# PSUM placement and reuse waits of the node-row transposes and table units in the prologue, with the point where the window bases are spread

A Trainium2 kernel in raw Bass, reviewed for correctness before it was run.

## The reference

~~~python
import numpy as np
import jax
import jax.numpy as jnp
def _softmax(x, axis=-1):
    return jax.nn.softmax(x, axis=axis)
def _gelu(x):
    return jax.nn.gelu(x, approximate=True)
def _silu(x):
    return jax.nn.silu(x)
def _sigmoid(x):
    return jax.nn.sigmoid(x)
def _layernorm(x, axis=-1, eps=1e-05):
    m = jnp.mean(x, axis=axis, keepdims=True)
    v = jnp.var(x, axis=axis, keepdims=True)
    return (x - m) / jnp.sqrt(v + eps)
def _scatter_add(tgt, idx, src, axis=0):
    return tgt.at[idx].add(src)
def _segment_sum(src, seg, n):
    return jax.ops.segment_sum(src, seg, n)
kernel_name = 'mk_gnn_preln_d1_gnn_r32_e89b06'
def setup_inputs(seed: int=0):
    np.random.seed(seed)
    _w = jnp.asarray
    def _rec_inputs():
        import jax
        import jax.numpy as jnp
        _gk = jax.random.key(seed)
        x = -0.000202 + 1 * jax.random.normal(jax.random.fold_in(_gk, 1), (3125, 128), jnp.float32)
        _s = jax.random.randint(jax.random.fold_in(_gk, 2), (50000,), 0, 3125, jnp.int32)
        _d = jax.random.randint(jax.random.fold_in(_gk, 3), (50000,), 0, 3125, jnp.int32)
        _loop = jnp.arange(3125, dtype=jnp.int32)
        src = jnp.concatenate([_s, _d, _loop])
        dst = jnp.concatenate([_d, _s, _loop])
        _o = jnp.argsort(dst, stable=True)
        src = src[_o]
        dst = dst[_o]
        edge_attr_64 = 0.000189758 + 1.00013 * jax.random.normal(jax.random.fold_in(_gk, 11), (103125, 64), jnp.float32)
        return (x, src, dst, edge_attr_64)
    x, src, dst, edge_attr_64 = _rec_inputs()
    def _L0_gnn_setup():
        import jax, jax.numpy as jnp
        import numpy as np
        N_NODES = 50000
        N_EDGES = 25000
        F_NODE = 128
        F_EDGE = 64
        Z_DIM = 2 * F_NODE + F_EDGE
        BN_EPS = 1e-05
        def _params(key):
            ks = jax.random.split(key, 16)
            s = 1.0 / np.sqrt(Z_DIM)
            p = {}
            for li, k4 in zip((1, 2), (ks[:8], ks[8:])):
                p[f'Wf{li}'] = jax.random.uniform(k4[0], (Z_DIM, F_NODE), jnp.float32, -s, s)
                p[f'bf{li}'] = jax.random.uniform(k4[1], (F_NODE,), jnp.float32, -s, s)
                p[f'Ws{li}'] = jax.random.uniform(k4[2], (Z_DIM, F_NODE), jnp.float32, -s, s)
                p[f'bs{li}'] = jax.random.uniform(k4[3], (F_NODE,), jnp.float32, -s, s)
                p[f'gamma{li}'] = jnp.ones((F_NODE,), jnp.float32)
                p[f'beta{li}'] = jnp.zeros((F_NODE,), jnp.float32)
                p[f'rmean{li}'] = jax.random.normal(k4[4], (F_NODE,), jnp.float32) * 0.1
                p[f'rvar{li}'] = jax.random.uniform(k4[5], (F_NODE,), jnp.float32, 0.5, 1.5)
            return p
        def _cgconv(x, src, dst, edge_attr, Wf, bf, Ws, bs, gamma, beta, rmean, rvar):
            z = jnp.concatenate([x[dst], x[src], edge_attr], axis=-1)
            msg = jax.nn.sigmoid(z @ Wf + bf) * jax.nn.softplus(z @ Ws + bs)
            n = x.shape[0]
            summed = jax.ops.segment_sum(msg, dst, num_segments=n)
            cnt = jax.ops.segment_sum(jnp.ones((dst.shape[0],), x.dtype), dst, num_segments=n)
            out = summed / jnp.maximum(cnt, 1.0)[:, None]
            out = (out - rmean) * jax.lax.rsqrt(rvar + BN_EPS) * gamma + beta
            return out + x
        key = jax.random.key(seed)
        k1, k2, k3, kp = jax.random.split(key, 4)
        inp = {'x': jax.random.normal(k1, (N_NODES, F_NODE), jnp.float32), 'edge_index': jax.random.randint(k2, (2, N_EDGES), 0, N_NODES, jnp.int64), 'edge_attr': jax.random.normal(k3, (N_EDGES, F_EDGE), jnp.float32)}
        inp.update(_params(kp))
        return inp
    _L0_gnn_all = _L0_gnn_setup()
    _L0_gnn_in = {k: v for k, v in _L0_gnn_all.items() if k in ('Wf1', 'bf1', 'Ws1', 'bs1', 'gamma1', 'beta1', 'rmean1', 'rvar1', 'Wf2', 'bf2', 'Ws2', 'bs2', 'gamma2', 'beta2', 'rmean2', 'rvar2')}
    del _L0_gnn_all
    return {'x': x, 'src': src, 'dst': dst, 'edge_attr_64': edge_attr_64, 'L0_gnn_Wf1': _L0_gnn_in['Wf1'], 'L0_gnn_bf1': _L0_gnn_in['bf1'], 'L0_gnn_Ws1': _L0_gnn_in['Ws1'], 'L0_gnn_bs1': _L0_gnn_in['bs1'], 'L0_gnn_gamma1': _L0_gnn_in['gamma1'], 'L0_gnn_beta1': _L0_gnn_in['beta1'], 'L0_gnn_rmean1': _L0_gnn_in['rmean1'], 'L0_gnn_rvar1': _L0_gnn_in['rvar1'], 'L0_gnn_Wf2': _L0_gnn_in['Wf2'], 'L0_gnn_bf2': _L0_gnn_in['bf2'], 'L0_gnn_Ws2': _L0_gnn_in['Ws2'], 'L0_gnn_bs2': _L0_gnn_in['bs2'], 'L0_gnn_gamma2': _L0_gnn_in['gamma2'], 'L0_gnn_beta2': _L0_gnn_in['beta2'], 'L0_gnn_rmean2': _L0_gnn_in['rmean2'], 'L0_gnn_rvar2': _L0_gnn_in['rvar2']}
def reference(x, src, dst, edge_attr_64, L0_gnn_Wf1, L0_gnn_bf1, L0_gnn_Ws1, L0_gnn_bs1, L0_gnn_gamma1, L0_gnn_beta1, L0_gnn_rmean1, L0_gnn_rvar1, L0_gnn_Wf2, L0_gnn_bf2, L0_gnn_Ws2, L0_gnn_bs2, L0_gnn_gamma2, L0_gnn_beta2, L0_gnn_rmean2, L0_gnn_rvar2):
    import jax
    import jax.numpy as jnp
    def _L0_gnn_ref(x, edge_index, edge_attr, Wf1, bf1, Ws1, bs1, gamma1, beta1, rmean1, rvar1, Wf2, bf2, Ws2, bs2, gamma2, beta2, rmean2, rvar2):
        import jax, jax.numpy as jnp
        import numpy as np
        N_NODES = 50000
        N_EDGES = 25000
        F_NODE = 128
        F_EDGE = 64
        Z_DIM = 2 * F_NODE + F_EDGE
        BN_EPS = 1e-05
        def _params(key):
            ks = jax.random.split(key, 16)
            s = 1.0 / np.sqrt(Z_DIM)
            p = {}
            for li, k4 in zip((1, 2), (ks[:8], ks[8:])):
                p[f'Wf{li}'] = jax.random.uniform(k4[0], (Z_DIM, F_NODE), jnp.float32, -s, s)
                p[f'bf{li}'] = jax.random.uniform(k4[1], (F_NODE,), jnp.float32, -s, s)
                p[f'Ws{li}'] = jax.random.uniform(k4[2], (Z_DIM, F_NODE), jnp.float32, -s, s)
                p[f'bs{li}'] = jax.random.uniform(k4[3], (F_NODE,), jnp.float32, -s, s)
                p[f'gamma{li}'] = jnp.ones((F_NODE,), jnp.float32)
                p[f'beta{li}'] = jnp.zeros((F_NODE,), jnp.float32)
                p[f'rmean{li}'] = jax.random.normal(k4[4], (F_NODE,), jnp.float32) * 0.1
                p[f'rvar{li}'] = jax.random.uniform(k4[5], (F_NODE,), jnp.float32, 0.5, 1.5)
            return p
        def _cgconv(x, src, dst, edge_attr, Wf, bf, Ws, bs, gamma, beta, rmean, rvar):
            z = jnp.concatenate([x[dst], x[src], edge_attr], axis=-1)
            msg = jax.nn.sigmoid(z @ Wf + bf) * jax.nn.softplus(z @ Ws + bs)
            n = x.shape[0]
            summed = jax.ops.segment_sum(msg, dst, num_segments=n)
            cnt = jax.ops.segment_sum(jnp.ones((dst.shape[0],), x.dtype), dst, num_segments=n)
            out = summed / jnp.maximum(cnt, 1.0)[:, None]
            out = (out - rmean) * jax.lax.rsqrt(rvar + BN_EPS) * gamma + beta
            return out + x
        src, dst = (edge_index[0], edge_index[1])
        x = _cgconv(x, src, dst, edge_attr, Wf1, bf1, Ws1, bs1, gamma1, beta1, rmean1, rvar1)
        x = _cgconv(x, src, dst, edge_attr, Wf2, bf2, Ws2, bs2, gamma2, beta2, rmean2, rvar2)
        return x
    edge_index = jnp.stack([src, dst])
    h = jnp.maximum(_layernorm(x, axis=-1), 0.0)
    x = x + _L0_gnn_ref(h, edge_index, edge_attr_64, L0_gnn_Wf1, L0_gnn_bf1, L0_gnn_Ws1, L0_gnn_bs1, L0_gnn_gamma1, L0_gnn_beta1, L0_gnn_rmean1, L0_gnn_rvar1, L0_gnn_Wf2, L0_gnn_bf2, L0_gnn_Ws2, L0_gnn_bs2, L0_gnn_gamma2, L0_gnn_beta2, L0_gnn_rmean2, L0_gnn_rvar2)
    return x
_drawn_inputs = setup_inputs
def setup_inputs(seed=0):
    import zlib
    import numpy as np
    out = dict(_drawn_inputs(seed))
    spreads = {'L0_gnn_gamma1': (1.0, 0.2),
     'L0_gnn_beta1': (0.0, 0.1),
     'L0_gnn_gamma2': (1.0, 0.2),
     'L0_gnn_beta2': (0.0, 0.1)}
    factors = {'edge_attr_64': 4.733,
     'L0_gnn_bf1': 8.0,
     'L0_gnn_bs1': 8.0,
     'L0_gnn_bf2': 8.0,
     'L0_gnn_bs2': 8.0}
    for name, (base, spread) in spreads.items():
        noise = np.random.default_rng([zlib.crc32(name.encode()), seed]).standard_normal(out[name].shape)
        drawn = base * np.exp(spread * noise) if base else spread * noise
        out[name] = jnp.asarray(drawn.astype(out[name].dtype))
    for name, factor in factors.items():
        out[name] = (out[name] * factor).astype(out[name].dtype)
    return out
~~~

## The kernel before

This version passed the check below.

Parts that the change does not touch are left out, as marked.

~~~python
from contextlib import ExitStack
import concourse.bass as bass
from concourse import mybir
F32 = mybir.dt.float32
BF16 = mybir.dt.bfloat16
I32 = mybir.dt.int32
ALU = mybir.AluOpType
ACT = mybir.ActivationFunctionType
AX_X = mybir.AxisListType.X
P = 128
WINDOW = 64
GROUP = 8
QUAD = 4
QUADS = GROUP // QUAD
UNIT = 5
BANK = 512
EPS = 1e-5
LAYERS = 2
def edge_groups(edges):
    return -(-edges // (P * GROUP))
def padded_nodes(nodes):
    return -(-(nodes + WINDOW + 1) // (P * UNIT)) * P * UNIT
def cgconv_kernel(nc, nodes, edges, x_rows, x_cols, src_cols, dst_cols, dst_row, edge_feats, w_src, w_dst,
                  w_edge, bias, params, out):
    F = x_rows.shape[1]
    FE = edge_feats.shape[0]
    C = 2 * F
    NODES = x_rows.shape[0]
    BLOCKS = NODES // P
    UNITS = BLOCKS // UNIT
    UCOLS = UNIT * P
    GROUPS = dst_cols.shape[1] // GROUP
    TILES = GROUPS * GROUP
    QN = GROUPS * QUADS
    GE = GROUP * P
    PAIRS = (GROUPS - 3) // 2
    SPAN = 2 * WINDOW
    WIDE = 3 * WINDOW
    PARTS = [(0, P), (P, WIDE - P)]
    QC = QUAD * C
    CHUNKS = [(c, min(BANK, NODES - c)) for c in range(0, NODES, BANK)]
    NCH = len(CHUNKS)
    assert F == P and FE + WINDOW == P and GROUPS > 11 and GROUPS % 2 == 1 and SPAN == P
    source_table = [nc.dram_tensor(f"source_table{l}", (NODES, C), F32).ap() for l in range(LAYERS)]
    target_table = [nc.dram_tensor(f"target_table{l}", (NODES, C), F32).ap() for l in range(LAYERS)]
    with ExitStack() as ctx:
        def sb(name, shape, dt=F32):
            return ctx.enter_context(nc.sbuf_tensor(name, shape, dt))
        def sem(name):
            return ctx.enter_context(nc.semaphore(name))
# ... lines 51 to 103 left out
        soft = sb("soft", [P, 4, QC])
        message = sb("message", [P, 4, QUAD * F])
        onehot = sb("onehot", [P, 2, GROUP * WINDOW])
        slot_i = sb("slot_i", [P, 2], I32)
        all_onehot = rows[:, :, :].rearrange("p b f -> p (b f)")
        node_ids = residual
        mean_all = z[:, :, :].rearrange("p s c -> p (s c)")
        ps = ctx.enter_context(nc.psum_tensor("ps", [P, 8 * BANK], F32))
        Z_AT = [0, QC]
        SUM_AT = [4 * BANK, 5 * BANK]
        CNT_AT = 6 * BANK
        TURNED_AT = SUM_AT[0] + 2 * WINDOW
        INVERSE_AT = 6 * BANK
        WIDE_TURNED_AT = INVERSE_AT + WIDE
        COUNT_AT = [at + WINDOW for at in SUM_AT]
        TABLE_AT = 7 * BANK
        WIDE_AT = [TABLE_AT, 0]
        UNIT_AT = [0, 3 * BANK]
        WARM_UP = 20
        x_landed = [sem(f"x_landed{u}") for u in range(UNITS)]
        xT_landed = sem("xT_landed")
        targets_landed = sem("targets_landed")
        source_weights_landed = sem("source_weights_landed")
        weights_landed = sem("weights_landed")
        params_landed = sem("params_landed")
        filled = sem("filled")
        constants_ready = sem("constants_ready")
        stats_ready = sem("stats_ready")
        moments_ready = sem("moments_ready")
        deviation_ready = sem("deviation_ready")
        rstd_ready = sem("rstd_ready")
        normed = sem("normed")
        weights_ready = sem("weights_ready")
        spread_done = sem("spread_done")
        affine_step = sem("affine_step")
        base_step = sem("base_step")
        base_row_ready = sem("base_row_ready")
# ... lines 141 to 184 left out
        g_rows = sem("g_rows")
        g_z = sem("g_z")
        g_dve = sem("g_dve")
        g_act = sem("g_act")
        g_chunk = sem("g_chunk")
        g_added = sem("g_added")
        residual_ready = sem("residual_ready")
        update_half = sem("update_half")
        nodes_updated = sem("nodes_updated")
        cleared = sem("cleared")
        out_stored = sem("out_stored")
        block = ctx.enter_context(nc.Block())
        PLAN = [("t", 0, 0)]
        for u in range(1, UNITS):
            PLAN += [("t", 0, u), ("s", 0, u - 1)]
        PLAN += [("s", 0, UNITS - 1)] + [("d", 0, u) for u in range(UNITS)]
        for l in range(1, LAYERS):
            PLAN += [(kind, l, u) for kind in "sd" for u in range(UNITS)]
        def takes(eng_kind, item):
            return sum((k == "d") == (eng_kind == "dve") for k, *_ in PLAN[:PLAN.index(item) + 1])
        TABLES_LAG = 8
        EARLY = 10
        assert EARLY * WINDOW <= UCOLS and EARLY > TABLES_LAG and UNITS > 1
        OUTPUT_LAG = 7
        LAYER_PAIRS = PAIRS + 1
        ALL_STORED = 32 * PAIRS + 64
        USES = [-(-GROUPS // 2), GROUPS // 2]
        def landings(layer, q, i):
            return i + (layer * USES[q] + 1)
        LAST_GROUP = GROUPS - 1
        SPARE = TILES - -(-edges // P)
        LAST_SLOT = 2 * (LAST_GROUP % 2) + 1
        assert SPARE < QUAD
        def rows_value(layer, q, h, i):
            value = landings(layer, q, i) * 16 * QUAD
            if 2 * q + h == LAST_SLOT:
                last = isinstance(i, int) and 2 * i + q == LAST_GROUP
                value = value - 16 * SPARE * (layer + last)
            return value
        def table_unit(table, u):
            return table[u * UCOLS:(u + 1) * UCOLS, :].rearrange("(k p) c -> p k c", p=P)
        def wait_taken(eng, item):
            kind = "dve" if item[0] == "d" else "act"
            eng.wait_ge(dve_took if kind == "dve" else act_took, takes(kind, item))
        def stage_total(layer, s):
            return 16 * (layer + 1) * len(range(s, UNITS, 2))
        def stage(table, u):
            ring = gathered if table == 0 else z
            flat = ring[:, :, :].rearrange("p s c -> p (s c)")
            at = 4 * QC - (1 + u % 2) * UNIT * C
            return flat[:, at:at + UNIT * C].rearrange("p (k c) -> p k c", c=C)
        def stage_wait(eng, layer, table, u):
            before = layer * len(range(u % 2, UNITS, 2)) + u // 2
            if before:
                eng.wait_ge(stage_stored[table][u % 2], 16 * before)
        def run_groups(eng, step, peel):
            last = peel + (GROUPS - 1 - peel) // 2 * 2
# ... lines 242 to 248 left out
        def is_sorted(eng):
            eng.wait_ge(flag_ready, 1)
            return eng.value_load(sorted_flag[0:1, 0:1], min_val=0, max_val=1)
        @block.sync
        def _(sp):
            for u in range(UNITS):
                sp.dma_start(rows[:, u * UNIT:(u + 1) * UNIT, :],
                             x_rows[u * UCOLS:(u + 1) * UCOLS, :].rearrange("(k p) f -> p k f", p=P))\
# ... lines 257 to 267 left out
            def store_table(layer, table, dram):
                for u in range(UNITS):
                    store_unit(layer, table, dram, u)
            def load_edges(layer, g, q, i):
                if isinstance(g, int) and g < 2:
                    if layer:
                        sp.wait_ge(z_ready, layer * QN)
                        for s in range(4):
                            sp.wait_ge(rows_landed[s], rows_value(layer - 1, s // 2, s % 2, USES[s // 2] - 1))
                else:
                    sp.wait_ge(z_ready, layer * QN + (g - 1) * QUADS)
                    sp.sem_inc(loads_open, 1)
# ... lines 280 to 293 left out
            def group_loads(layer):
                def step(g, q, i):
# ... lines 296 to 299 left out
                    if not (layer == 0 and isinstance(g, int) and g < 2):
                        load_window(layer, g, q)
                return step
            def target_in_dram(layer):
                for s in range(2):
# ... lines 305 to 308 left out
            def general_loads(layer):
                with sp.Fori(0, TILES) as t:
                    T = t + layer * TILES
# ... lines 312 to 353 left out
            def group_traffic(layer):
# ... lines 355 to 363 left out
                def finish():
                    if layer == 0:
                        for pair in range((GROUPS + 1 - TABLES_LAG) // 2, PAIRS):
                            store_pair(pair)
                        store_wide()
                    else:
                        for pair in range((GROUPS - OUTPUT_LAG) // 2, PAIRS):
                            store_output(pair)
                        store_wide_output()
                return step, finish
            sp.dma_start(xT[:, :], x_cols).then_inc(xT_landed, 16)
            sp.wait_ge(targets_landed, 16)
            store_table(0, 0, source_table[0])
            flag = is_sorted(sp)
            with sp.If(flag == 1):
                load_edges(0, 0, 0, 0)
                load_edges(0, 1, 1, 0)
                for u in range(UNITS):
                    store_unit(0, 1, target_table[0], u)
                    if u == 1:
# ... lines 384 to 396 left out
            with sp.Else():
                for layer in range(LAYERS):
# ... lines 399 to 401 left out
                    general_loads(layer)
                for u in range(UNITS):
                    sp.wait_ge(nodes_updated, UNITS * (LAYERS - 1) + u + 1)
                    sp.dma_start(out[:, u * UCOLS:(u + 1) * UCOLS], hT[:, u * UCOLS:(u + 1) * UCOLS])\
                        .then_inc(out_stored, 16)
                sp.wait_ge(out_stored, 16 * UNITS)
        @block.gpsimd
        def _(pool):
# ... lines 410 to 428 left out
            def gathers(layer):
                def step(g, q, i):
                    pool.wait_ge(src_landed[q], 16 * landings(layer, q, i))
                    for h in range(QUADS):
# ... lines 433 to 438 left out
                        for k in range(QUAD - SPARE * last):
                            t = h * QUAD + k
                            pool.indirect_dma_start(
                                out=gathered[:, slot, k * C:(k + 1) * C], out_offset=None,
                                in_=source_table[layer][0:nodes, :],
                                in_offset=bass.IndirectOffsetOnAxis(ap=src_i[:, q, t:t + 1], axis=0))\
                                .then_inc(rows_landed[slot], 16)
                return step
            def general_gathers(layer):
                with pool.Fori(0, TILES) as t:
                    T = t + layer * TILES
                    pool.wait_ge(g_loaded, (T + 1) * 48)
                    pool.sem_inc(g_open, 1)
                    for k, table in enumerate((source_table, target_table)):
                        pool.indirect_dma_start(
                            out=gathered[:, 0, k * C:(k + 1) * C], out_offset=None, in_=table[layer],
                            in_offset=bass.IndirectOffsetOnAxis(ap=slot_i[:, k:k + 1], axis=0))\
                            .then_inc(g_rows, 16)
# ... lines 457 to 464 left out
                        pool.wait_ge(pair_stored, ALL_STORED)
                    run_groups(pool, gathers(layer), 2)
            with pool.Else():
                for layer in range(LAYERS):
                    if layer:
                        pool.wait_ge(update_half, layer * UNITS)
                        nc.gpsimd.memset(sums[:, :], 0.0).then_inc(cleared, 1)
                        source_stored(layer)
                    general_gathers(layer)
        @block.scalar
        def _(act):
            act.dma_start(par[:, :, :], params).then_inc(params_landed, 16)
            act.dma_start(wsrc[:, :, :], w_src.rearrange("l p c -> p l c")).then_inc(source_weights_landed, 16)
            act.wait_ge(params_landed, 16)
            act.wait_ge(constants_ready, 1)
            nc.scalar.activation(spread[:, :], par[:, :, 3], ACT.Sqrt, bias=eps[:, 0:1]).then_inc(spread_done, 1)
            def take_rows(u):
                act.wait_ge(unit_made, PLAN.index(("t", 0, u)) + 1)
                at = UNIT_AT[PLAN.index(("t", 0, u)) % 2]
                nc.scalar.activation(hT[:, u * UCOLS:(u + 1) * UCOLS], ps[:, at:at + UCOLS], ACT.Relu)\
                    .then_inc(act_took, 1)
            def take_deviation(u):
                act.wait_ge(moments_ready, (u + 1) * UNIT)
                blocks = slice(u * UNIT, (u + 1) * UNIT)
                nc.scalar.activation(deviation[:, blocks], moments[:, blocks, 1], ACT.Sqrt, bias=eps[:, 0:1])\
                    .then_inc(deviation_ready, 1)
            def take_source(layer, u):
                i = PLAN.index(("s", layer, u))
                act.wait_ge(unit_made, i + 1)
                stage_wait(act, layer, 0, u)
                at = UNIT_AT[i % 2]
                nc.scalar.activation(stage(0, u), ps[:, at:at + UNIT * C].rearrange("p (k c) -> p k c", c=C),
                                     ACT.Copy).then_inc(act_took, 1)
            def softplus_gates(layer):
                def gate(n, s):
                    act.wait_ge(soft_ready, n + 1)
                    half = soft[:, s, :].rearrange("p (t c) -> p t c", c=C)[:, :, 0:F]
                    nc.scalar.activation(half, half, ACT.Exp, scale=-1.0).then_inc(gates_ready, 1)
                def step(g, q, i):
                    if layer == 0 and q == 1 and not (isinstance(g, int) and g < 5):
                        take_inverse(i - 2)
                    for h in range(QUADS):
                        n = g * QUADS + h + layer * QN
                        s = 2 * q + h
                        act.wait_ge(z_added, n + 1)
                        if not (isinstance(n, int) and n < 4):
                            act.wait_ge(messages_ready, n - 3)
                        nc.scalar.activation(soft[:, s, :], z[:, s, :], ACT.Abs).then_inc(act_step, 1)
                        act.wait_ge(act_step, 2 * n + 1)
# ... lines 514 to 522 left out
                def finish():
# ... lines 524 to 526 left out
                    if layer == 0:
                        take_pair(PAIRS - 1)
                        take_inverse(PAIRS)
                        take_wide()
                return step, finish
            def general_softplus(layer):
                with act.Fori(0, TILES) as t:
                    T = t + layer * TILES
# ... lines 535 to 542 left out
            def take_inverse(pair):
# ... lines 544 to 549 left out
                act.sem_inc(takes_open, 1)
                size = WIDE if isinstance(pair, int) and pair == PAIRS else SPAN
                first = act.value_load(pair_first[0:1, bass.ds(pair, 1)], min_val=0, max_val=NODES - size)
                nc.scalar.activation(inverse[:, bass.ds(first, size)], ps[:, INVERSE_AT:INVERSE_AT + size], ACT.Copy)\
# ... lines 554 to 566 left out
            AHEAD = min(3, UNITS)
            for u in range(UNITS):
                take_deviation(u)
                if u >= AHEAD:
                    take_rows(u - AHEAD)
            nc.scalar.preload_act_table_set("natural_log_exp_and_others")
            for kind, l, u in PLAN:
                if l == 0 and kind == "t" and u >= UNITS - AHEAD:
                    take_rows(u)
                elif l == 0 and kind == "s":
                    take_source(0, u)
            flag = is_sorted(act)
# ... lines 579 to 583 left out
            with act.Else():
                for layer in range(LAYERS):
                    if layer:
                        for u in range(UNITS):
                            take_source(layer, u)
                    general_softplus(layer)
        @block.vector
        def _(dve):
# ... lines 592 to 606 left out
            row_moments(0)
            for u in range(1, UNITS):
                row_moments(u)
                norm_rows(u - 1)
                if u == 1:
                    dve.wait_ge(source_weights_landed, 16)
                    nc.vector.tensor_scalar(wsrc[:, :, 0:F], wsrc[:, :, 0:F], -1.0, None, ALU.mult)\
                        .then_inc(weights_ready, 1)
            norm_rows(UNITS - 1)
            dve.wait_ge(targets_landed, 16)
            nc.vector.tensor_copy(dst_f[:, :], dst_i[:, :]).then_inc(base_step, 1)
# ... lines 618 to 621 left out
            dve.wait_ge(constants_ready, 7)
            nc.vector.tensor_scalar(window_ids[:, :], base[:, :], part_id[:, 0:1], None, ALU.add)\
                .then_inc(base_step, 1)
            nc.vector.tensor_tensor(dst_rel[:, :].rearrange("p (g t) -> p g t", t=GROUP),
# ... lines 626 to 628 left out
            nc.vector.tensor_scalar(pair_first[0:1, 0:PAIRS], base_row[0:1, 1:2 * PAIRS:2],
                                    float(NODES - SPAN), None, ALU.min).then_inc(base_step, 1)
            nc.vector.tensor_scalar(pair_first[0:1, PAIRS:PAIRS + 1], base_row[0:1, 2 * PAIRS + 1:2 * PAIRS + 2],
                                    float(NODES - WIDE), None, ALU.min).then_inc(base_step, 1)
            dve.wait_ge(base_step, 6)
            nc.vector.tensor_scalar(in_window[:, :], dst_rel[:, :], 0.0, None, ALU.is_ge).then_inc(base_step, 1)
            dve.wait_ge(base_step, 7)
            nc.vector.scalar_tensor_tensor(out=in_window[:, :], in0=dst_rel[:, :], scalar=float(WINDOW - 1),
# ... lines 637 to 642 left out
            dve.wait_ge(base_step, 9)
            nc.vector.tensor_scalar(gaps_bad[:, :], gaps[:, :], float(WINDOW), None, ALU.is_gt)\
                .then_inc(base_step, 1)
            dve.wait_ge(base_step, 11)
# ... lines 647 to 653 left out
            dve.wait_ge(in_window_summed, 1)
            nc.vector.tensor_scalar(sorted_flag[0:1, 0:1], ps[0:1, TABLE_AT + GROUPS:TABLE_AT + GROUPS + 1], float(edges), None,
                                    ALU.is_equal).then_inc(flag_ready, 1)
            dve.wait_ge(weights_landed, 16 * 4)
            for ap in (wdst[:, :, 0:F], biasb[:, :, 0:F]):
                nc.vector.tensor_scalar(ap, ap, -1.0, None, ALU.mult).then_inc(weights_ready, 1)
            edge_gate = right[WINDOW:P, :, :, :].rearrange("p l s c -> p (l s) c")[:, :, 0:F]
            nc.vector.tensor_scalar(edge_gate, edge_gate, -1.0, None, ALU.mult).then_inc(weights_ready, 1)
            dve.wait_ge(weights_ready, 4)
            def batch_norms():
                dve.wait_ge(spread_done, 1)
                nc.vector.reciprocal(scale[:, :], spread[:, :]).then_inc(affine_step, 1)
                dve.wait_ge(affine_step, 1)
                nc.vector.tensor_tensor(scale[:, :], scale[:, :], par[:, :, 0], ALU.mult).then_inc(affine_step, 1)
                dve.wait_ge(affine_step, 2)
                nc.vector.tensor_tensor(meanscale[:, :], scale[:, :], par[:, :, 2], ALU.mult).then_inc(affine_step, 1)
                dve.wait_ge(affine_step, 3)
                nc.vector.tensor_tensor(shift[:, :], par[:, :, 1], meanscale[:, :], ALU.subtract)\
                    .then_inc(affine_step, 1)
                dve.wait_ge(affine_step, 4)
            def take_target(layer):
                for u in range(UNITS):
                    i = PLAN.index(("d", layer, u))
                    dve.wait_ge(unit_made, i + 1)
                    stage_wait(dve, layer, 1, u)
                    at = UNIT_AT[i % 2]
                    nc.vector.tensor_tensor(stage(1, u),
                                            ps[:, at:at + UNIT * C].rearrange("p (k c) -> p k c", c=C),
                                            biasb[:, layer, :].unsqueeze(1).broadcast_to([P, UNIT, C]),
                                            ALU.add).then_inc(dve_took, 1)
            def messages(layer):
                def spread_targets(g, q, i):
                    dve.wait_ge(dst_landed[q], 16 * landings(layer, q, i))
                    if not (isinstance(g, int) and g < 2):
                        dve.wait_ge(z_ready, (g - 1) * QUADS + layer * QN)
                    nc.vector.tensor_scalar(left[0:WINDOW, q, :], dst_b[:, q, :],
                                            window_ids[0:WINDOW, bass.ds(g, 1)], None, ALU.is_equal)\
                        .then_inc(spread_ready, 1)
                def add_rows(n, k, s):
                    if layer == 0 and isinstance(n, int) and n in (1, 2):
                        dve.wait_ge(stage_stored[1][n % 2], stage_total(0, n % 2))
                    dve.wait_ge(z_ready, n + 1)
                    dve.wait_ge(rows_landed[s], k)
                    at = Z_AT[s % 2]
                    nc.vector.tensor_tensor(z[:, s, :], ps[:, at:at + QC], gathered[:, s, :], ALU.add)\
                        .then_inc(z_added, 1)
                def softplus(n, s):
                    dve.wait_ge(logs_ready, n + 1)
                    nc.vector.scalar_tensor_tensor(out=soft[:, s, :], in0=z[:, s, :], scalar=0.0,
                                                   in1=soft[:, s, :], op0=ALU.max, op1=ALU.add)\
                        .then_inc(soft_ready, 1)
                def product(n, s, early):
# ... lines 706 to 724 left out
                def add_sums(g, q, win, means):
                    dve.wait_ge(quads_summed, (g + 1) * QUADS + layer * QN)
                    if isinstance(g, int) and g + layer == 0:
                        dve.wait_ge(g_added, 1)
                    else:
                        if isinstance(g, int) and g == 0:
                            dve.wait_ge(cleared, 1)
                        dve.wait_ge(sums_added, g + layer * GROUPS)
                        if not isinstance(means, int):
                            dve.wait_ge(pair_mean, means + layer * LAYER_PAIRS)
                        elif max(means, 0) + layer:
                            dve.wait_ge(pair_mean, max(means, 0) + layer * LAYER_PAIRS)
                    nc.vector.tensor_tensor(sums[:, win], sums[:, win], ps[:, SUM_AT[q]:SUM_AT[q] + WINDOW], ALU.add)\
                        .then_inc(sums_added, 1)
# ... lines 739 to 750 left out
                def bound_counts(pair, win, added):
                    size = WIDE if isinstance(pair, int) and pair == PAIRS else SPAN
                    dve.wait_ge(counts_added, added)
                    if not (isinstance(pair, int) and pair == 0):
                        dve.wait_ge(counts_turned, pair)
                    nc.vector.tensor_scalar(bounded[0:1, 0:size], counts[0:1, win], 1.0, None,
                                            ALU.max).then_inc(counts_bounded, 1)
                def invert_counts(pair, turned, parts):
                    dve.wait_ge(counts_turned, pair + 1)
# ... lines 760 to 775 left out
                def update_pair(pair, win, means, to):
                    dve.wait_ge(pair_mean, pair + (layer * LAYER_PAIRS + 1))
                    if not (isinstance(pair, int) and pair == 0):
                        if layer == 0:
                            dve.wait_ge(pair_made, pair)
                            dve.wait_ge(residual_added, pair)
                        else:
                            dve.wait_ge(pair_out_stored, 16 * pair)
                    elif layer:
                        dve.wait_ge(pair_made, LAYER_PAIRS + 1)
                        dve.wait_ge(residual_added, LAYER_PAIRS)
                    nc.vector.scalar_tensor_tensor(
                        out=to, in0=means, scalar=shift[:, layer:layer + 1],
                        in1=(hT if layer == 0 else residual)[:, win], op0=ALU.add, op1=ALU.add)\
                        .then_inc(pair_updated, 1)
                def add_residual(pair, win, values):
# ... lines 792 to 847 left out
                def finish():
# ... lines 849 to 853 left out
                    if layer == 0:
                        add_sums(g - 2, q, wins[g - 2], PAIRS - 1)
                        softplus(end - 1, 2 * q + 1)
                    else:
                        softplus(end - 1, 2 * q + 1)
                        product(end - 2, 2 * q, False)
# ... lines 860 to 877 left out
                    if layer == 0:
                        add_residual(PAIRS, wide, wide_h[:, :])
                        nc.vector.memset(sums[:, :], 0.0).then_inc(cleared, 1)
                return step, finish
            def general_messages(layer):
                dve.wait_ge(constants_ready, 7)
                with dve.Fori(0, TILES) as t:
                    T = t + layer * TILES
# ... lines 886 to 890 left out
                    nc.vector.tensor_tensor(z[:, 1, 0:C], z[:, 0, 0:C], gathered[:, 0, C:2 * C], ALU.add)\
                        .then_inc(g_dve, 1)
                    nc.vector.tensor_scalar(all_onehot, node_ids[:, :], dst_f[:, bass.ds(t, 1)], None,
                                            ALU.is_equal).then_inc(g_dve, 1)
                    dve.wait_ge(g_act, T * 4 + 3)
                    nc.vector.scalar_tensor_tensor(out=soft[:, 0, 0:C], in0=z[:, 1, 0:C], scalar=0.0,
                                                   in1=soft[:, 0, 0:C], op0=ALU.max, op1=ALU.add)\
                        .then_inc(g_dve, 1)
                    dve.wait_ge(g_act, T * 4 + 4)
# ... lines 900 to 910 left out
            def update_nodes(layer):
                for u in range(UNITS):
                    cols = slice(u * UCOLS, (u + 1) * UCOLS)
                    i = layer * UNITS + u
                    nc.vector.scalar_tensor_tensor(out=mean_all[:, cols], in0=sums[:, cols],
                                                   scalar=scale[:, layer:layer + 1], in1=inverse[:, cols],
                                                   op0=ALU.mult, op1=ALU.mult).then_inc(update_half, 1)
                    dve.wait_ge(update_half, i + 1)
                    nc.vector.scalar_tensor_tensor(out=hT[:, cols], in0=mean_all[:, cols],
                                                   scalar=shift[:, layer:layer + 1],
                                                   in1=(xT if layer == LAYERS - 1 else hT)[:, cols],
                                                   op0=ALU.add, op1=ALU.add).then_inc(nodes_updated, 1)
            def target_stages_stored(layer):
# ... lines 924 to 934 left out
            with dve.Else():
                target_stages_stored(0)
                dve.wait_ge(xT_landed, 16)
                for layer in range(LAYERS):
                    if layer:
                        dve.wait_ge(nodes_updated, UNITS * layer)
                        nc.vector.tensor_tensor(xT[:, :], hT[:, :], xT[:, :], ALU.add).then_inc(residual_ready, 1)
                        dve.wait_ge(residual_ready, 1)
                        take_target(layer)
                        target_stages_stored(layer)
                        dve.wait_ge(cleared, layer)
                    general_messages(layer)
                    dve.wait_ge(g_added, (layer + 1) * TILES * NCH + 1)
                    if layer == 0:
                        nc.vector.tensor_scalar(counts[:, :], counts[:, :], 1.0, None, ALU.max)\
                            .then_inc(counts_bounded, 1)
                        dve.wait_ge(counts_bounded, 1)
                        nc.vector.reciprocal(inverse[:, :], counts[:, :]).then_inc(counts_inverted, 1)
                        dve.wait_ge(counts_inverted, 1)
                    update_nodes(layer)
        @block.tensor
        def _(pe):
            def make(i):
                kind, layer, u = PLAN[i]
                if i >= 2:
                    wait_taken(pe, PLAN[i - 2])
                at = UNIT_AT[i % 2]
                if kind == "t":
                    pe.wait_ge(normed, (u + 1) * UNIT)
                elif layer:
                    pe.wait_ge(nodes_updated, (layer - 1) * UNITS + u + 1)
                else:
                    wait_taken(pe, ("t", 0, u))
                for k in range(UNIT):
                    b = u * UNIT + k
                    if kind == "t":
                        last = nc.tensor.transpose(ps[:, at + k * P:at + (k + 1) * P], rows[:, b, :], ident[:, :])
                    else:
                        last = nc.tensor.matmul(ps[:, at + k * C:at + (k + 1) * C], hT[:, b * P:(b + 1) * P],
                                                (wsrc if kind == "s" else wdst)[:, layer, :],
                                                start=True, stop=True)
                last.then_inc(unit_made, 1)
            def spread_base():
                pe.wait_ge(base_row_ready, 1)
                nc.tensor.matmul(ps[:, TABLE_AT:TABLE_AT + GROUPS], ones[0:1, :], base_row[0:1, 1:GROUPS + 1],
                                 start=True, stop=True).then_inc(base_spread, 1)
            def sum_in_window():
                pe.wait_ge(in_window_ready, 1)
                nc.tensor.matmul(ps[0:1, TABLE_AT + GROUPS:TABLE_AT + GROUPS + 1], in_window_n[:, 0:1],
                                 ones[:, 0:1], start=True, stop=True).then_inc(in_window_summed, 1)
            def products(layer):
                def multiply(g, q, i, h):
                    n = g * QUADS + h + layer * QN
                    if h == 0:
                        pe.wait_ge(feats_landed[q], 16 * landings(layer, q, i))
                        pe.wait_ge(window_landed[q], 16 * landings(layer, q, i))
                        pe.wait_ge(spread_ready, g + (layer * GROUPS + 1))
                    if not (isinstance(n, int) and n < 2):
                        pe.wait_ge(z_added, n - 1)
                    for k in range(QUAD):
                        e = (h * QUAD + k) * P
                        last = nc.tensor.matmul(ps[:, Z_AT[h] + k * C:Z_AT[h] + (k + 1) * C],
                                                left[:, q, e:e + P], right[:, layer, q, :],
# ... lines 998 to 1042 left out
                def make_rows(values, bank):
                    size = values.shape[1]
                    nc.tensor.matmul(ps[0:size, bank:bank + C], values, wsrc[:, layer + 1, :], start=True, stop=True)
                    nc.tensor.matmul(ps[0:size, bank + C:bank + 2 * C], values, wdst[:, layer + 1, :],
                                     start=True, stop=False)
                    return nc.tensor.matmul(ps[0:size, bank + C:bank + 2 * C], ones[0:1, 0:size],
                                            biasb[0:1, layer + 1, :], start=False, stop=True)
                def make_pair(pair):
# ... lines 1051 to 1082 left out
                def finish():
# ... lines 1084 to 1098 left out
                    if layer == 0:
                        bias_wide()
                        make_wide()
                return step, finish
            def general_products(layer):
                with pe.Fori(0, TILES) as t:
                    T = t + layer * TILES
# ... lines 1106 to 1113 left out
                                             all_onehot[:, at:at + width], start=True, stop=True)
                        nc.tensor.matmul(ps[:, SUM_AT[0]:SUM_AT[0] + width], message[:, 0, 0:F],
                                         all_onehot[:, at:at + width], start=True, stop=True)\
                            .then_inc(g_chunk, 1)
            pe.wait_ge(filled, 1)
            for _ in range(WARM_UP):
                nc.tensor.matmul(ps[:, TABLE_AT:TABLE_AT + BANK], count_ones[:, :],
                                 count_ones[:, 0:1].broadcast_to([P, BANK]), start=True, stop=True)
            pe.wait_ge(constants_ready, 3)
            def make_layer(layer):
                for i, (kind, l, u) in enumerate(PLAN):
                    if l == layer:
                        if layer == 0 and kind == "s" and u == 0:
                            pe.wait_ge(weights_ready, 1)
                        if layer == 0 and kind == "d" and u == 0:
                            sum_in_window()
                            pe.wait_ge(weights_ready, 4)
                        make(i)
                        if layer == 0 and kind == "s" and u == min(1, UNITS - 2):
                            spread_base()
                for item in PLAN:
                    if item[1] == layer and item[0] != "t" and item[2] == UNITS - 1:
                        wait_taken(pe, item)
            make_layer(0)
            flag = is_sorted(pe)
            with pe.If(flag == 1):
                for layer in range(LAYERS):
                    step, finish = products(layer)
                    run_groups(pe, step, 8)
                    finish()
            with pe.Else():
                for layer in range(LAYERS):
                    if layer:
                        make_layer(layer)
                    general_products(layer)
def laid_out(x, src, dst, edge_attr_64, weights):
    import numpy as np
    nodes, edges = x.shape[0], src.shape[0]
    NN, TILES = padded_nodes(nodes), edge_groups(edges) * GROUP
# ... lines 1153 to 1160 left out
    F = x.shape[1]
    w = [np.concatenate([weights[f"Wf{l}"], weights[f"Ws{l}"]], axis=1) for l in (1, 2)]
    return {
        "x_rows": x_rows,
        "x_cols": np.ascontiguousarray(x_rows.T),
# ... lines 1166 to 1177 left out
def kernel(**inputs):
# ... lines 1179 to 1186 left out
    args = {n: nc.dram_tensor(n, v.shape, mybir.dt.from_np(v.dtype), kind="ExternalInput").ap()
            for n, v in arrays.items()}
    out = nc.dram_tensor("out", arrays["x_cols"].shape, F32, kind="ExternalOutput").ap()
    cgconv_kernel(nc, nodes, edges, out=out, **args)
    r = run_bass_kernel_spmd(nc, [arrays], core_ids=[0])
    return np.ascontiguousarray(r.results[0]["out"][:, :nodes].T)
~~~

## The change

The transposed node rows get their own PSUM region at `ROWS_AT` (banks 6 and 7), so the source and target table units have the two regions of `UNIT_AT` to themselves. Each unit then waits only for the previous user of its own region, through `last_there`, so transposes and table products overlap more freely. The row region reaches into the bank that `spread_base` writes, so `spread_base` moves later in the plan and waits until the last row unit has been taken.

~~~diff
--- before.py
+++ after.py
@@ -118,8 +118,9 @@
         COUNT_AT = [at + WINDOW for at in SUM_AT]
         TABLE_AT = 7 * BANK
         WIDE_AT = [TABLE_AT, 0]
         UNIT_AT = [0, 3 * BANK]
+        ROWS_AT = 6 * BANK
         WARM_UP = 20
         x_landed = [sem(f"x_landed{u}") for u in range(UNITS)]
         xT_landed = sem("xT_landed")
         targets_landed = sem("targets_landed")
@@ -199,8 +200,16 @@
             PLAN += [("t", 0, u), ("s", 0, u - 1)]
         PLAN += [("s", 0, UNITS - 1)] + [("d", 0, u) for u in range(UNITS)]
         for l in range(1, LAYERS):
             PLAN += [(kind, l, u) for kind in "sd" for u in range(UNITS)]
+        TABLES = [item for item in PLAN if item[0] != "t"]
+        def unit_at(item):
+            return ROWS_AT if item[0] == "t" else UNIT_AT[TABLES.index(item) % 2]
+        def last_there(item):
+            if item[0] == "t":
+                return ("t", item[1], item[2] - 1) if item[2] else None
+            i = TABLES.index(item)
+            return TABLES[i - 2] if i >= 2 else None
         def takes(eng_kind, item):
             return sum((k == "d") == (eng_kind == "dve") for k, *_ in PLAN[:PLAN.index(item) + 1])
         TABLES_LAG = 8
         EARLY = 10
@@ -479,9 +488,9 @@
             act.wait_ge(constants_ready, 1)
             nc.scalar.activation(spread[:, :], par[:, :, 3], ACT.Sqrt, bias=eps[:, 0:1]).then_inc(spread_done, 1)
             def take_rows(u):
                 act.wait_ge(unit_made, PLAN.index(("t", 0, u)) + 1)
-                at = UNIT_AT[PLAN.index(("t", 0, u)) % 2]
+                at = ROWS_AT
                 nc.scalar.activation(hT[:, u * UCOLS:(u + 1) * UCOLS], ps[:, at:at + UCOLS], ACT.Relu)\
                     .then_inc(act_took, 1)
             def take_deviation(u):
                 act.wait_ge(moments_ready, (u + 1) * UNIT)
@@ -491,9 +500,9 @@
             def take_source(layer, u):
                 i = PLAN.index(("s", layer, u))
                 act.wait_ge(unit_made, i + 1)
                 stage_wait(act, layer, 0, u)
-                at = UNIT_AT[i % 2]
+                at = unit_at(("s", layer, u))
                 nc.scalar.activation(stage(0, u), ps[:, at:at + UNIT * C].rearrange("p (k c) -> p k c", c=C),
                                      ACT.Copy).then_inc(act_took, 1)
             def softplus_gates(layer):
                 def gate(n, s):
@@ -675,9 +684,9 @@
                 for u in range(UNITS):
                     i = PLAN.index(("d", layer, u))
                     dve.wait_ge(unit_made, i + 1)
                     stage_wait(dve, layer, 1, u)
-                    at = UNIT_AT[i % 2]
+                    at = unit_at(("d", layer, u))
                     nc.vector.tensor_tensor(stage(1, u),
                                             ps[:, at:at + UNIT * C].rearrange("p (k c) -> p k c", c=C),
                                             biasb[:, layer, :].unsqueeze(1).broadcast_to([P, UNIT, C]),
                                             ALU.add).then_inc(dve_took, 1)
@@ -955,11 +964,11 @@
         @block.tensor
         def _(pe):
             def make(i):
                 kind, layer, u = PLAN[i]
-                if i >= 2:
-                    wait_taken(pe, PLAN[i - 2])
-                at = UNIT_AT[i % 2]
+                before, at = last_there(PLAN[i]), unit_at(PLAN[i])
+                if before:
+                    wait_taken(pe, before)
                 if kind == "t":
                     pe.wait_ge(normed, (u + 1) * UNIT)
                 elif layer:
                     pe.wait_ge(nodes_updated, (layer - 1) * UNITS + u + 1)
@@ -975,8 +984,9 @@
                                                 start=True, stop=True)
                 last.then_inc(unit_made, 1)
             def spread_base():
                 pe.wait_ge(base_row_ready, 1)
+                wait_taken(pe, ("t", 0, UNITS - 1))
                 nc.tensor.matmul(ps[:, TABLE_AT:TABLE_AT + GROUPS], ones[0:1, :], base_row[0:1, 1:GROUPS + 1],
                                  start=True, stop=True).then_inc(base_spread, 1)
             def sum_in_window():
                 pe.wait_ge(in_window_ready, 1)
@@ -1128,9 +1138,9 @@
                         if layer == 0 and kind == "d" and u == 0:
                             sum_in_window()
                             pe.wait_ge(weights_ready, 4)
                         make(i)
-                        if layer == 0 and kind == "s" and u == min(1, UNITS - 2):
+                        if layer == 0 and kind == "s" and u == max(UNITS - 3, 0):
                             spread_base()
                 for item in PLAN:
                     if item[1] == layer and item[0] != "t" and item[2] == UNITS - 1:
                         wait_taken(pe, item)
~~~

## The check

The check is the build for the chip, then a run in the instruction-level simulator with its race detector on. The run must end, and the outputs must be finite and agree with the reference within bounds. The ways it can end:

A. it passes
B. a data race: two accesses to the same memory (SBUF, PSUM or DRAM) that nothing orders, a PSUM bank conflict among them
C. a semaphore race: a wait that different increments can meet, or an increment or clear that is not ordered with a wait and can change what the wait sees
D. deadlock or hang: instructions wait on each other for ever, whether the build finds the cycle, the simulator stops, or the run times out
E. NaN or inf turns up in an output or on the way
F. wrong values: finite, but they differ from the reference by more than the check allows
G. a read of memory that was never written or still holds another tile's data, or an access out of bounds
H. the build refuses the kernel: no space, an operand or instruction that the hardware rules do not allow, or a check of the builder such as low-precision accumulation
I. the chip stops the program with an error

## The review, before the run

Sizes. `padded_nodes(3125)` is ceil(3190/640)·640 = 3200, so BLOCKS = 25, UNITS = 5 and UCOLS = 640. There are 103125 edges, so GROUPS = 101. Layer 0 of PLAN is: 0 t0, 1 t1, 2 s0, 3 t2, 4 s1, 5 t3, 6 s2, 7 t4, 8 s3, 9 s4, 10–14 d0–d4.

**PSUM regions.** A table unit is 5·256 = 1280 columns, so `UNIT_AT` covers banks 0–2 and 3–5. Rows at `ROWS_AT` = 3072 run to 3712, which is bank 6 and the first 128 columns of bank 7. Each 128-column transpose and each 256-column product stays within one bank. The row region overlaps `TABLE_AT` = 3584, where the warm-up and `spread_base` (columns 3584–3684) write. The warm-up precedes t0 in TensorE order, so it is safe.

**Rows reuse.** t(u) waits for t(u-1) through `last_there`, and ScalarE reads `ps[:, at:at + UCOLS]` only after `unit_made`. There is one buffer, but write and read are ordered, so no bank collision.

**Table reuse.** TABLES is s0–s4, d0–d4, then layer 1. Each entry waits for the entry two before it, which has the same parity and so the same region. For example, d0 waits for s3 and d1 for s4. `take_source` and `take_target` use the same `unit_at`, so producer and reader agree. Safe.

**Take order on ScalarE.** `take_rows(0)` and `take_rows(1)` come in the deviation loop. The PLAN loop then gives s0, t2, s1, t3, s2, t4, s3, s4. This is PLAN order, so the counts from `takes` are valid for `act_took`.

**spread_base (least trusted).** It now contains `wait_taken(pe, ("t", 0, UNITS - 1))`, the wait for t4. `takes("act", ("t", 0, 4))` counts the non-"d" items in PLAN[:8], which is 8, so TensorE waits for `act_took >= 8`.

The call site is `if layer == 0 and kind == "s" and u == max(UNITS - 3, 0)`, which gives u = 2. It runs directly after `make(6)`, which is s2. The next item, t4 at index 7, has not been issued.

At that point `unit_made` can reach only 7. ScalarE takes t0, t1, s0, t2, s1, t3 and s2, so `act_took` reaches 7. It then stops in `take_rows(4)` at `act.wait_ge(unit_made, PLAN.index(("t", 0, u)) + 1)`, which asks for 8.

TensorE waits for `act_took` 8 and ScalarE waits for `unit_made` 8. Only `make(7)` can raise `unit_made` to 8, and it stands behind `spread_base` in TensorE's program. `act_took` rises in `take_rows` and `take_source`, and ScalarE's program order puts no other take before that one.

The others follow. VectorE lacks the base spread, so `flag_ready` never rises and the branches on `is_sorted` are not reached. Source table stores stop after s2. The s unit that follows t4 is u = UNITS - 2 = 3. The old `min(1, UNITS - 2)` placed the call after s1, which was harmless because `spread_base` then had no wait on a row unit. UNITS ≥ 3 always meets this cycle.

**Other checks.** With the wait, the `TABLE_AT` write cannot race ScalarE's read of bank 7. `CNT_AT` and `INVERSE_AT` in bank 6 are used only after the flag, after all row takes. The change alters no arithmetic, dtype or operand shape. `sum_in_window` at column 3685 comes before d0 and after t4. No new semaphore is added, and `act_took` still has one incrementing engine. Nothing before the block reads unwritten PSUM.

A 1%, B 2%, C 1%, D 94%, E 0%, F 1%, G 0%, H 1%, I 0%.

Forecast: D

## The result

The version deadlocked.

~~~text
DeadlockException: Deadlock detected!
simulate(): machine quiescent with 11 timeline(s) still parked — deadlock:
  core 0 I-1127: parked on SemWait { wait: SyncWait { sync_type: semaphore, id: 129, ant_name: Some("stage_stored0_0"), wait_mode: sem_ge_imm, wait_value: Some(48), wait_reg: None }, receive_overhead_ns: 8 }
  core 0 I-1550: parked on SemWait { wait: SyncWait { sync_type: semaphore, id: 126, ant_name: Some("unit_made"), wait_mode: sem_ge_imm, wait_value: Some(8), wait_reg: None }, receive_overhead_ns: 8 }
  core 0 I-1552: parked on DeviceAcquire { device: Engine { engine: Activation, component: WAIT_STAGE }, role: OTHER, parts: DeviceParts { mask: 65535, mode: 0 } }
  core 0 I-2402: parked on SemWait { wait: SyncWait { sync_type: semaphore, id: 122, ant_name: Some("base_spread"), wait_mode: sem_ge_imm, wait_value: Some(1), wait_reg: None }, receive_overhead_ns: 7 }
  core 0 I-2404: parked on DeviceAcquire { device: Engine { engine: DVE, component: WAIT_STAGE }, role: OTHER, parts: DeviceParts { mask: 65535, mode: 0 } }
  core 0 I-4115: parked on DeviceAcquire { device: Engine { engine: PE, component: WAIT_STAGE }, role: OTHER, parts: DeviceParts { mask: 65535, mode: 0 } }
  core 0 I-4115: parked on SemWait { wait: SyncWait { sync_type: semaphore, id: 127, ant_name: Some("act_took"), wait_mode: sem_ge_imm, wait_value: Some(8), wait_reg: None }, receive_overhead_ns: 29 }
  core 0 I-4117: parked on DeviceAcquire { device: Engine { engine: PE, component: WAIT_STAGE }, role: OTHER, parts: DeviceParts { mask: 65535, mode: 0 } }
  core 0 I-71: parked on SemWait { wait: SyncWait { sync_type: semaphore, id: 127, ant_name: Some("act_took"), wait_mode: sem_ge_imm, wait_value: Some(9), wait_reg: None }, receive_overhead_ns: 0 }
  Core 0: ACT waits for PE, PE waits for ACT.
  The program has branches, so an instruction said to be still to come may never run.
  Core 0: ACT is stuck at I-1550 (Activation, kernel.py:493): unit_made (Sem126) is 7 and must be >= 8. PE I-4122 (Matmult, kernel.py:980) would add 1, but comes 6 instructions after I-4115, where PE is stuck; 17 more instructions would add to it.
  Core 0: PE is stuck at I-4115 (Matmult, kernel.py:989): act_took (Sem127) is 7 and must be >= 8. ACT I-1550 (Activation, kernel.py:493) would add 1, but ACT is stuck at it; 7 more instructions would add to it.
  Core 0: PL is stuck at I-1127 (EventSemaphore, just before kernel.py:260): stage_stored0_0 (Sem129) is 32 and must be >= 48. SP I-73 (DMACopy, kernel.py:276) would add 16, but comes 1 instruction after I-71, where SP is stuck; 3 more instructions would add to it.
[cut]
~~~

## The repair

A later version passed the same check. Against the failing version:

~~~diff
--- before.py
+++ after.py
@@ -1133,19 +1133,19 @@
             def make_layer(layer):
                 for i, (kind, l, u) in enumerate(PLAN):
                     if l == layer:
                         if layer == 0 and kind == "s" and u == 0:
                             pe.wait_ge(weights_ready, 1)
                         if layer == 0 and kind == "d" and u == 0:
                             sum_in_window()
                             pe.wait_ge(weights_ready, 4)
                         make(i)
-                        if layer == 0 and kind == "s" and u == max(UNITS - 3, 0):
+                        if layer == 0 and kind == "s" and u == UNITS - 2:
                             spread_base()
                 for item in PLAN:
                     if item[1] == layer and item[0] != "t" and item[2] == UNITS - 1:
                         wait_taken(pe, item)
             make_layer(0)
             flag = is_sorted(pe)
             with pe.If(flag == 1):
                 for layer in range(LAYERS):
                     step, finish = products(layer)
~~~

## Why

**The fault.** Two lines of the change contradict each other. `spread_base` gained `wait_taken(pe, ("t", 0, UNITS - 1))`. Its call moved to `if layer == 0 and kind == "s" and u == max(UNITS - 3, 0):`.

With 3125 nodes UNITS is 5. The wait therefore names t4, and the call sits after s2. Layer 0 of PLAN runs t0, t1, s0, t2, s1, t3, s2, t4, s3, s4, so t4 (index 7) is the item right after s2 (index 6).

**TensorE in code order.** It issues `make(6)` for s2, then the wait in `spread_base`, then `make(7)` for t4. `takes("act", ("t", 0, 4))` counts the non-"d" items of PLAN[:8], which is 8. TensorE waits for `act_took` to reach 8 before it can issue t4.

**ScalarE in code order.** With AHEAD = 3, the deviation loop takes t0 and t1. The PLAN loop then takes s0, t2, s1, t3 and s2, which brings `act_took` to 7. The next take is t4, behind `act.wait_ge(unit_made, PLAN.index(("t", 0, u)) + 1)`, which asks for 8. After `make(6)`, `unit_made` is 7.

Each engine waits for an increment that stands behind the other's wait. The tool prints exactly this: `unit_made` "is 7 and must be >= 8", and `act_took` "is 7 and must be >= 8".

The remaining counts agree. PLAN has 15 items for layer 0 and 10 for layer 1, so 18 increments of `unit_made` are left (the named one and 17 more). ScalarE has 15 takes in all, so 8 are left (the named one and 7 more).

**The bystanders.**
- SP waits for `act_took` 9, the count for s3.
- GpSimd waits for `stage_stored0_0` 48 and sees 32, which matches the s0 and s2 stores with s4 missing.
- VectorE waits for `base_spread`, which in the printed code only the blocked matmul raises.

**The repair.** It changes one line: the call now follows s at `u == UNITS - 2`, which is s3 at index 8. PLAN appends `("t", 0, u), ("s", 0, u - 1)`, so s(UNITS - 2) always comes directly after the last row unit.

TensorE now issues t4 first and `unit_made` reaches 8. ScalarE takes t4, `act_took` reaches 8, and the wait in `spread_base` is met. `make(8)` before it needs the takes of s1 (through `last_there`) and t3 (through `wait_taken(pe, ("t", 0, u))`), `act_took` 5 and 6, which are already done.

This cures the fault. The wait is kept and the program order now agrees with it. The new regions (`ROWS_AT`, `unit_at`, `last_there`) are untouched, and the repaired version passed with them, so they did not cause the hang.

Dropping the wait and leaving the call after s2 would not have been a cure (not run). Rows occupy columns 3072–3711 and the base spread occupies 3584–3684. t4's transposes would then write over the bases, or ScalarE could read bank 7 while `spread_base` writes it. The base spread belongs after the last row take.

**Not settled.** The output was cut after the entry for GpSimd. Some of the lines in which the bystanders wait are left out above, so their exact places are read from the semaphore names and values.

## On a chip

The chip would very likely hang too (not run): neither semaphore can advance, and the Trainium skill's "TensorE: Matmul & The Clock Gate" says matmuls stay in program order, with only weight loads pulled ahead, so t4's transposes cannot pass the blocked matmul. This rests on the code and on that page; the Trainium skill's "Debugging Trainium Hangs" lists unsatisfiable semaphore waits among the usual causes of a hang.

## The review in hindsight

The forecast was right, and the review named the two waits that the tool then printed. The step that decided it was to expand PLAN with UNITS = 5 and place the call in it: "It runs directly after `make(6)`, which is s2. The next item, t4 at index 7, has not been issued."

Turning `wait_taken` into a number (8) and counting ScalarE's takes up to its own wait (7) closed the cycle from both sides.

The knock-on effects it listed were borne out where the tool shows them: VectorE lacks the base spread, and the source table stores stop after s2.

It also pointed to the s unit after t4, u = UNITS - 2, which is the position the repair uses. No real flaw shows in the deciding argument.

## What to carry to other kernels

When a change adds a wait to a helper and also moves its call, write out the issuing engine's program order with real sizes. Confirm that the work whose completion is awaited was issued before the call. Then walk the other engine up to its own next wait and compare both counts: if each semaphore is one short and the missing increment stands behind the other wait, the two engines hang. Here the fix was to move the waiting work behind the producer and keep the wait that guards the shared bank; after such a move, check the waits and the bank's other users again at the new place.
